# A change to a kernel

A Trainium2 kernel in raw Bass. Each change is traced through the code before it is run; then its result is given, and at the end why.

## The inputs

From the reference program:

~~~python
kernel_name = 'mk_perceiver_d1_seqx_r4_0b481d'
~~~

The reference program's inputs, by name, type and shape:

~~~text
x: float32 [4, 256, 256]
ctx_1024: float32 [4, 4096, 256]
mask_BxS2_bf1: bool [4, 4096]
L0_xattn_Wq: float32 [256, 1024]
L0_xattn_Wk: float32 [256, 1024]
L0_xattn_Wv: float32 [256, 1024]
L0_xattn_Wo: float32 [1024, 256]
L0_xattn_inv_temp: float32 [16]
L0_attn_rby: float32 [3]
L0_attn_Wq: float32 [256, 256]
L0_attn_bq: float32 [256]
L0_attn_Wk: float32 [256, 256]
L0_attn_bk: float32 [256]
L0_attn_Wv: float32 [256, 256]
L0_attn_bv: float32 [256]
L0_attn_Wo: float32 [256, 256]
L0_attn_bo: float32 [256]
L0_attn_ln_gamma: float32 [256]
L0_attn_ln_beta: float32 [256]
L0_ffn_w_gate: float32 [704, 256]
L0_ffn_w_up: float32 [704, 256]
L0_ffn_w_down: float32 [256, 704]
~~~

## The kernel

This version passes the check below. Parts that the changes do not touch are left out, as marked.

~~~python
import math
from contextlib import ExitStack
import numpy as np
import concourse.bass as bass
from concourse import mybir
F32 = mybir.dt.float32
F32R = mybir.dt.float32r
BF16 = mybir.dt.bfloat16
I32 = mybir.dt.int32
U8 = mybir.dt.uint8
U32 = mybir.dt.uint32
ALU = mybir.AluOpType
ACT = mybir.ActivationFunctionType
AX = mybir.AxisListType
RMAX = bass.bass_isa.ReduceOp.max
P = 128
B, T, DM = 4, 256, 256
S = 4096
H, D = 16, 64
TOPK = 32
NB = 2 * H // 2 // 2
PAIRS = B * NB
TT = T // P
CH = 1024
NC = S // CH
GRP = 128
NG = S // GRP
RUN = 512
RUNS = B * S // RUN
SLOW = 8 * NG
MASKED = -1.0e30
LOWEST = -3.0e38
EPS = 1e-5
WHOLE = (3,)
SPLIT = [c for c in range(NC) if c not in WHOLE]
PARTS = 1
assert 0 in SPLIT
def lows(tile, c):
    return len(SPLIT) * tile + SPLIT.index(c) + 1
def pair_schedule():
    behind = {(1, 0): ["V0"], (1, 2): ["V1"], (1, 3): ["V2"], (2, 0): ["V3"], (2, 1): ["K0"], (2, 2): ["QO"], (2, 3): ["K1"], (3, 0): ["K2"], (3, 2): ["OP"], (3, 3): ["K3"]}
    order = []
    for j in range(4):
        for c in range(NC):
            order += [("S", j, c), ("T", j, c)]
            for what in behind.get((j, c), []):
                order.append((what, 0, 0) if what in ("QO", "OP") else (what[0], int(what[1]), 0))
    return order
ORDER = pair_schedule()
USES = len(ORDER)
assert USES % 3 == 0
PROLOGUE = [("X", c, 0) for c in range(2)] + [("Q", 0, 0)] + [("K", n, 0) for n in range(NC)]
def uses_of(g):
    def there(use):
        kind, j, _ = use
        late = (kind == "T" and j < 2) or kind == "OP"
        if g == 0:
            return not late
        if g == PAIRS - 1:
            return kind != "K"
        if g == PAIRS:
            return late or kind == "QO"
        return True
# ... lines 64 to 68 left out
INDEX = {}
# ... lines 70 to 74 left out
PLACES = list(INDEX)
for _g in range(1, PAIRS - 1):
    assert all(INDEX[(_g, u)] == INDEX[(1, u)] + (_g - 1) * USES for u in ORDER)
def use_index(g, use):
    if isinstance(g, int):
        return INDEX[(g, use)]
    return g * USES + (INDEX[(1, use)] - USES)
def occupant(g, use):
    like = g if isinstance(g, int) else 2
    g0, before = PLACES[INDEX[(like, use)] - 3]
    return (g0 - like, before), g
def use_slot(g, use):
    return INDEX[(g if isinstance(g, int) else 1, use)] % 3
def build(nc, x, ctx_t, mask, w_pack, w_out, out, **later):
    with nc.sbuf_tensor("x_sb", [P, B * TT, DM], F32) as x_sb, nc.sbuf_tensor("ident", [P, P], F32) as ident:
        with ExitStack() as ctx:
            cross_attention(nc, ctx, x, ctx_t, mask, w_pack, w_out, x_sb, ident)
        with ExitStack() as ctx:
            self_attention_and_ffn(nc, ctx, x_sb, ident, out, **later)
def cross_attention(nc, ctx, x, ctx_t, mask, w_pack, w_out, x_sb, ident):
    def sb(name, shape, dt=F32):
        return ctx.enter_context(nc.sbuf_tensor(name, shape, dt))
    def psum(name, shape, dt=F32):
        return ctx.enter_context(nc.psum_tensor(name, shape, dt))
    def sem(name):
        return ctx.enter_context(nc.semaphore(name))
    WQ, WK, WT = 0, 4 * P, 6 * P
# ... lines 102 to 185 left out
    LOOPS = PAIRS // 2
    @block.sync
    def _(sp):
        def load_weights(p):
            sp.dma_start(weights[:], w_pack[p, :, 0:WT + 2]).then_inc(weights_in, 16)
        def load_weights_v(p):
            sp.dma_start(weights_v[:], w_pack[p, :, WT + 2:]).then_inc(weights_v_in, 16)
        def load_wo(g, parity, p):
            sp.dma_start(wo_sb[:, parity, :], w_out[p]).then_inc(wo_in[parity], 16)
        def load_ctx(b, n):
            sp.dma_start(ctx_sb[:, :, n * CH:(n + 1) * CH],
                         ctx_t[b, :, :, n * CH:(n + 1) * CH].rearrange("c p s -> p c s")).then_inc(ctx_in[n], 16)
        sp.dma_start(x_sb[:], x.rearrange("b (t p) c -> p (b t) c", p=P)).then_inc(x_in, 16)
        sp.dma_start(mask_u8, mask.rearrange("b (n k) -> (b n) k", k=RUN)).then_inc(mask_in, 16)
        load_weights(0)
        for n in range(NC):
            load_ctx(0, n)
        load_weights_v(0)
        load_wo(0, 0, 0)
        sp.wait_ge(ring_full, use_index(-1, ("K", NC - 1, 0)) + 1)
        load_weights(1)
        for k in range(PAIRS):
            if k % NB == NB - 1 and k + 1 < PAIRS:
                for n in range(NC):
                    sp.wait_ge(ring_full, use_index(k, ("V", n, 0)) + 1)
                    load_ctx((k + 1) // NB, n)
            if k + 1 < PAIRS:
                sp.wait_ge(ring_full, use_index(k, ("V", NC - 1, 0)) + 1)
                load_weights_v((k + 1) % NB)
            if k + 2 < PAIRS:
                sp.wait_ge(ring_full, use_index(k, ("K", NC - 1, 0)) + 1)
                load_weights((k + 2) % NB)
            if k + 1 < PAIRS:
                sp.wait_ge(ring_full, use_index(k, ORDER[-1]) + 1)
                load_wo(k + 1, (k + 1) % 2, (k + 1) % NB)
    @block.gpsimd
    def _(pool):
        pool.memset(ident[:], 0.0).then_inc(ident_step, 1)
        pool.memset(pick[:], 0.0).then_inc(ident_step, 1)
        pool.wait_ge(ident_step, 2)
# ... lines 226 to 235 left out
        def reduce_suspect(t):
            pool.wait_ge(suspect_sent, t + 1)
            pool.tensor_tensor(suspect_twice[:], suspect[:], suspect[:], ALU.add).then_inc(suspect_step, 1)
            pool.wait_ge(suspect_step, 1)
            pool.partition_all_reduce(suspect_all[:], suspect_twice[:], P, RMAX).then_inc(suspect_step, 1)
            pool.wait_ge(suspect_step, 2)
            pool.tensor_copy(suspect_int[:, 0:1], suspect_all[:]).then_inc(suspect_step, 1)
            pool.wait_ge(suspect_step, 3)
            pool.sem_clear(suspect_step)
            pool.sem_inc(suspect_ready, 1)
        def add_output(g, row):
            pool.wait_ge(ring_free, use_index(g + 1, ("OP", 0, 0)) + 1)
            pool.tensor_tensor(row, row, o_proj[:], ALU.add).then_inc(x_added, 1)
        def x_rows(g):
            if isinstance(g, int):
                b = g // NB
                return x_sb[:, b * TT:(b + 1) * TT, :]
            return x_sb[:, bass.ds((g // NB) * TT, TT), :]
        def addition(rows, c):
            pool.tensor_tensor(pool_waited[rows, c:c + 1], ident[rows, 0:1], ident[rows, 0:1], ALU.add)
        def split_keys(g, head, c, ready):
            rows = slice(head * D, (head + 1) * D)
# ... lines 258 to 268 left out
        def split_q(g, head, ready):
            pool.wait_ge(ring_free, ready + 1)
            addition(slice(0, P), NC)
            pool.tensor_scalar(q_high[:, head], q_both[:, head], 1.0, 1.0, ALU.mult, ALU.mult).then_inc(q_high_done, 1)
            pool.wait_ge(q_high_done, 2 * g + head + 1)
            pool.tensor_tensor(q_low[:, head], q_both[:, head], q_high[:, head].bitcast(F32), ALU.subtract)\
                .then_inc(q_split, 1)
            pool.wait_ge(q_split, 2 * g + head + 1)
# ... lines 277 to 324 left out
    def _(dve):
        steps = [0]
        def then(ins):
            steps[0] += 1
            ins.then_inc(ln_step, 1)
            dve.wait_ge(ln_step, steps[0])
        dve.memset(eps_col[:], EPS)
        dve.wait_ge(mask_in, 16)
        dve.tensor_scalar(counts, mask_u8, 0.5, None, ALU.is_lt, ALU.add, accum_out=missing[:])\
            .then_inc(missing_counted, 1)
        dve.wait_ge(ident_step, 3)
        dve.tensor_tensor(fold[:], ident[:, 0:D], ident[:, D:2 * D], ALU.add).then_inc(fold_ready, 1)
        dve.wait_ge(x_in, 16)
        for i in range(B * TT):
# ... lines 339 to 349 left out
        def group_tops(g, j, c):
            if c == 0 and not (isinstance(g, int) and g == 0 and j == 0):
                dve.wait_ge(suspect_sent, 4 * g + j)
            dve.wait_ge(ring_free, use_index(g, ("S", j, c)) + 1)
            dve.memset(waited[:, c:c + 1], 0.0)
            for k in range(c * (CH // GRP), (c + 1) * (CH // GRP)):
                last = dve.max(cand[:, 8 * k:8 * k + 8], scores[:, j % 2, k * GRP:(k + 1) * GRP])
            return last
# ... lines 358 to 360 left out
            def replaced(r):
                return dve.match_replace(cand_left[:], top[:, q, 8 * r - 8:8 * r], cand[:] if r == 1 else cand_left[:],
                                         LOWEST)
            def next_eight(r):
                return dve.max(top[:, q, 8 * r:8 * r + 8], cand_left[:])
# ... lines 366 to 398 left out
        def keep(t, q, c):
            dve.wait_ge(exp_done, 4 * t + c + 1)
            chunk = probs[:, q, c * CH:(c + 1) * CH]
            dve.scalar_tensor_tensor(out=chunk, in0=scores[:, q, c * CH:(c + 1) * CH],
                                     scalar=top[:, q, TOPK - 1:TOPK], in1=chunk, op0=ALU.is_ge, op1=ALU.mult,
                                     accum_out=part_sums[:, q, 1, c:c + 1]).then_inc(masked, 1)
        def sum_parts(t, q):
            dve.wait_ge(masked, 4 * t + NC)
            dve.tensor_reduce(row_sums[:, q, :], part_sums[:, q], AX.X, ALU.add).then_inc(sums_ready, 1)
        def divisor(t, q):
            dve.wait_ge(sums_ready, t + 1)
            dve.scalar_tensor_tensor(out=denom[:, q:q + 1], in0=row_sums[:, q, 0:1], scalar=1e-8,
                                     in1=row_sums[:, q, 1:2], op0=ALU.mult, op1=ALU.add).then_inc(denom_ready, 1)
        def inverse(t, q):
            dve.wait_ge(denom_ready, t + 1)
            dve.reciprocal(inv_denom[:, q:q + 1], denom[:, q:q + 1]).then_inc(norm_ready, 1)
        def low_turned(g, j, c):
            k = c % PARTS
            dve.wait_ge(ring_free, use_index(g, ("T", j, c)) + 1)
            dve.tensor_tensor(parts[:, k, 1, :], ring[use_slot(g, ("T", j, c))][:], parts[:, k, 0, :].bitcast(F32),
                              ALU.subtract).then_inc(turned_low, 1)
# ... lines 420 to 469 left out
    def _(act):
        act.wait_ge(ln_step, 2)
        act.activation(std, mean_var[:, :, 1:2], ACT.Sqrt, bias=eps_col[:]).then_inc(std_ready, 1)
        def copy(dst, src):
            return act.activation(dst, src, ACT.Copy)
        def take_q(slot):
            for head in range(2):
                ins = act.activation(q_both[:, head, :], ring[slot][:, head * T:(head + 1) * T], ACT.Copy,
                                     scale=weights[:, WT + head:WT + head + 1])
            return ins
        def take_kv(n, slot):
            return copy(keys[:, n * CH:(n + 1) * CH], ring[slot][:])
        for use in PROLOGUE:
# ... lines 483 to 492 left out
        def exponentials(t, q, c):
            if c == 0:
                act.wait_ge(max_ready, t + 1)
            act.activation(probs[:, q, c * CH:(c + 1) * CH], scores[:, q, c * CH:(c + 1) * CH], ACT.Exp,
                           bias=neg_max[:, q:q + 1], scale=float(D) ** -0.5,
                           accum_out=part_sums[:, q, 0, c:c + 1]).then_inc(exp_done, 1)
        def take_raw(t, j):
            act.wait_ge(pv_done, 4 * t + 4)
            copy(o_raw[:], o_acc[:, j % 2, :]).then_inc(raw_taken, 1)
        def take_output(t, j):
            head, half = j // 2, j % 2
            act.wait_ge(folded, t + 1)
            act.wait_ge(norm_ready, t + 1)
            act.activation(o_pair[:, half, head * D:(head + 1) * D], o_folded[:, j % 2, 0:D], ACT.Copy,
                           scale=inv_denom[:, j % 2:j % 2 + 1]).then_inc(o_read, 1)
        def pair(g, parity):
            first, last, left = (isinstance(g, int) and g == k for k in (0, PAIRS - 1, PAIRS))
            for use in (uses_of(g) if isinstance(g, int) else ORDER):
# ... lines 511 to 521 left out
                elif kind == "T":
                    if c in SPLIT and not (first and j == 2 and c < PARTS):
                        act.wait_ge(pv_done, 4 * (t - 2) + (c - PARTS + 1 if c >= PARTS else SPLIT[c - PARTS] - 3))
                    copy(parts[:, c % PARTS, 0, :] if c in SPLIT else probs[:, j % 2, c * CH:(c + 1) * CH],
                         ring[slot][:]).then_inc(ring_free, 1)
                elif kind in "KV":
                    if kind == "V":
                        act.wait_ge(keys_low, 8 if first else 8 * g + 4 + j + 1)
                    elif kind == "K":
                        act.wait_ge(v_low, 4 * g + j + 1)
# ... lines 532 to 559 left out
    def _(pe):
        def begin(g, use):
            index = use_index(g, use)
            if not (isinstance(index, int) and index < 3):
                pe.wait_ge(ring_free, index - 2)
                (g0, (kind, j, c)), at = occupant(g, use)
                if kind == "T" and c in SPLIT:
                    pe.wait_ge(turned_low, lows(4 * (at + g0) + j - 2, c))
        def turn_x(c, slot):
            for i in range(B * TT):
                last = pe.transpose(ring[slot][:, i * P:(i + 1) * P], xn[:, i, c * P:(c + 1) * P], ident[:])
            return last
        def project_q(g, slot):
            if isinstance(g, int):
                at = g // NB * T
            else:
                at = (g // NB) * T
            for head in range(2):
                for c in range(2):
                    w = WQ + (2 * c + head) * P
                    last = pe.matmul(ring[slot][:, head * T:(head + 1) * T],
                                     weights[:, w:w + P],
                                     xnT[:, c, bass.ds(at, T)], start=(c == 0), stop=(c == 1))
            return last
        def project_k(n, slot):
            for u in range(CH // 512):
                for c in range(2):
                    at = n * CH + u * 512
                    w = WK + c * P
                    last = pe.matmul(ring[slot][:, u * 512:(u + 1) * 512], weights[:, w:w + P],
                                     ctx_sb[:, c, at:at + 512], start=(c == 0), stop=(c == 1))
            return last
        def project_v(n, slot):
            for i in range(CH // P):
                for c in range(2):
                    at = n * CH + i * P
                    w = c * P
                    last = pe.matmul(ring[slot][:, i * P:(i + 1) * P], ctx_sb[:, c, at:at + P],
                                     weights_v[:, w:w + P], start=(c == 0), stop=(c == 1))
            return last
        def need_context(g, n):
            pe.wait_ge(ctx_in[n], (g // NB) * 16 + 16)
        pe.wait_ge(ident_step, 3)
        pe.wait_ge(xn_ready, 1)
        for use in PROLOGUE:
# ... lines 605 to 639 left out
        def add_parts(tile, j):
            pe.wait_ge(raw_taken, tile + 1)
            if not (isinstance(tile, int) and tile < 2):
                pe.wait_ge(o_read, tile - 1)
            for i in range(2):
                last = pe.matmul(o_folded[:, j % 2, 0:D], o_raw[:, i * P:(i + 1) * P], fold[:], start=(i == 0), stop=(i == 1))
            last.then_inc(folded, 1)
        def pair(g, i, parity, with_mask):
            first, last, left = (isinstance(g, int) and g == k for k in (0, PAIRS - 1, PAIRS))
            def last_chunk(j):
                multiply_values(4 * g + j - 3, (j - 3) % 4, NC - 1, g if j == 3 else g - 1,
                                use_index(g, ("T", j - 1, NC - 1)) if j else use_index(g - 1, ("T", 3, NC - 1)))
            for use in (uses_of(g) if isinstance(g, int) else ORDER):
# ... lines 653 to 663 left out
                if kind == "S":
                    head, half = j // 2, j % 2
                    b = g // NB
                    if half == 0:
                        pe.wait_ge(keys_low, 8 * g + (2 * c + head if first else 4 * head + c) + 1)
                    if half == 0 and c == 0:
                        pe.wait_ge(q_split, 2 * g + head + 1)
# ... lines 671 to 723 left out
        def all_pairs(with_mask):
            pair(0, 0, 0, with_mask)
            pair(1, 0, 1, with_mask)
            with pe.Fori(1, PAIRS // 2 - 1) as i:
                pair(2 * i, i, 0, with_mask)
                pair(2 * i + 1, i, 1, with_mask)
            pair(PAIRS - 2, PAIRS // 2 - 1, 0, with_mask)
            pair(PAIRS - 1, PAIRS // 2 - 1, 1, with_mask)
            pair(PAIRS, PAIRS // 2, 0, with_mask)
# ... lines 733 to 738 left out
I = 704
IT = -(-I // P)
FH, FD = 16, 16
FPAD = 32
QC = FH * FPAD // P
HG = 4
UNITS = TT * (FH // HG)
BLK = 16
PHASE = 0.1 * math.sin(2.0 * math.pi * 0.25)
OUT_EPS = 0.1 * math.sin(2.0 * math.pi * 0.5)
ROUND_HALF = 1.5 * 2.0 ** 22
ROUND_ONE = 1.5 * 2.0 ** 23
ROUND_TWO = 1.5 * 2.0 ** 24
TWO_PI_A = 6.28125
TWO_PI_B = float(np.float32(2.0 * math.pi - 6.28125))
TWO_PI_C = 2.0 * math.pi - 6.28125 - TWO_PI_B
PI_BELOW = 3.1415925
def head_of(u, h):
    return h * (FH // HG) + u % (FH // HG)
def self_attention_and_ffn(nc, ctx, x_sb, ident, out, sa_wq, sa_wk, sa_wv, sa_wo, sa_cols, sa_rows, rby, freqs, positions,
                           w_gate, w_up, w_down):
    def sb(name, shape, dt=F32):
        return ctx.enter_context(nc.sbuf_tensor(name, shape, dt))
    def psum(name, shape, dt=F32):
        return ctx.enter_context(nc.psum_tensor(name, shape, dt))
    def sem(name):
        return ctx.enter_context(nc.semaphore(name))
# ... lines 766 to 783 left out
    encoding = sb("encoding", [P, TT, DM])
    gate_in = sb("gate_in", [P, IT * DM])
    up_in = sb("up_in", [P, IT * DM])
    down_in = sb("down_in", [P, TT * I])
    gateT = sb("gateT", [P, 2, IT * P])
    upT = sb("upT", [P, 2, IT * P])
    downT = sb("downT", [P, IT, DM])
    WIDE = IT * DM
    qa = sb("qa", [P, WIDE])
    qb = sb("qb", [P, WIDE])
    qn = sb("qn", [P, WIDE])
    scale = sb("scale", [P, WIDE // BLK])
    inv_scale = sb("inv_scale", [P, WIDE // BLK])
    stats2 = sb("stats2", [P, TT, 6])
    mv2 = sb("mv2", [P, TT, 2])
# ... lines 799 to 808 left out
    inv_sums = sb("inv_sums", [P, TT, FH])
    eT_sb = sb("eT_sb", [P, 2, HG * TT * P])
    o_sb = sb("o_sb", [P, TT, DM])
    y_sb = sb("y_sb", [P, TT, DM])
    xf = sb("xf", [P, TT, DM])
    xfq = sb("xfq", [P, TT, DM])
    silu_sb = sb("silu_sb", [P, I])
    h_sb = sb("h_sb", [P, I])
    hq_sb = sb("hq_sb", [P, I])
    hT_sb = sb("hT_sb", [P, IT * P])
    x_out = sb("x_out", [P, TT, DM])
    logits = [psum(f"logits{i}", [P, HG * T]) for i in range(2)]
    eT_ps = psum("eT_ps", [P, HG * TT * P])
    o_ps = psum("o_ps", [P, 512])
    turn_ps = psum("turn_ps", [P, 512])
    consts_in = sem("consts_in")
    ffn_in = sem("ffn_in")
    prep_step = sem("prep_step")
    reduced_ready = sem("reduced_ready")
    encoding_ready = sem("encoding_ready")
    w_quant = sem("w_quant")
    w_turned = sem("w_turned")
    w_taken = sem("w_taken")
    dve_step = sem("dve_step")
    var_ready = sem("var_ready")
# ... lines 834 to 837 left out
    q_full, k_full, v_full = sem("q_full"), sem("k_full"), sem("v_full")
    q_taken, k_taken, v_taken = sem("q_taken"), sem("k_taken"), sem("v_taken")
    logits_full, top_ready, exp_ready = sem("logits_full"), sem("top_ready"), sem("exp_ready")
    eT_full, eT_taken, av_done = sem("eT_full"), sem("eT_taken"), sem("av_done")
    proj_full = sem("proj_full")
    gate_full, up_full, silu_ready = sem("gate_full"), sem("up_full"), sem("silu_ready")
    hq_ready, hT_full, hT_taken = sem("hq_ready"), sem("hT_full"), sem("hT_taken")
    down_full, row_done, out_done = sem("down_full"), sem("row_done"), [sem(f"out_done{i}") for i in range(TT)]
    block = ctx.enter_context(nc.Block())
    HALVES = [(0, 512), (512, I - 512)]
    def weight_turned(dst, n):
        if dst == 2:
            return downT[:, 2 * n:2 * n + 2, :].rearrange("p a c -> p (a c)")
        return (gateT, upT)[dst][:, n, :]
    WEIGHT_TURNS = [(0, 0), (0, 1), (1, 0), (1, 1), (2, 0), (2, 1), (2, 2)]
    @block.sync
    def _(sp):
        for dst, src in ((wq_sb, sa_wq), (wk_sb, sa_wk), (wv_sb, sa_wv), (wo2_sb, sa_wo), (cols, sa_cols),
                         (rows, sa_rows), (rby_sb, rby), (freqs_sb, freqs), (pos_sb, positions)):
            sp.dma_start(dst[:], src).then_inc(consts_in, 16)
        for dst, src in ((gate_in, w_gate), (up_in, w_up), (down_in, w_down)):
            sp.dma_start(dst[:], src).then_inc(ffn_in, 16)
        out_rows = out.rearrange("b (t p) c -> b p t c", p=P)
        with sp.Fori(0, B) as b:
            for half in range(TT):
                sp.wait_ge(row_done, b * TT + half + 1)
                sp.dma_start(out_rows[b, :, half, :], x_out[:, half, :]).then_inc(out_done[half], 16)
        for half in range(TT):
            sp.wait_ge(out_done[half], 16 * B)
    @block.vector
    def _(dve):
        class Chain:
            def __init__(self, sem):
                self.sem, self.n = sem, 0
            def __call__(self, ins):
                self.n += 1
                ins.then_inc(self.sem, 1)
                dve.wait_ge(self.sem, self.n)
            def restart(self):
                self.n += 1
                dve.memset(small[:], 0.0).then_inc(self.sem, 1)
                dve.wait_ge(self.sem, self.n)
                dve.sem_clear(self.sem)
        def quantise(link, dst, src, n):
            k = n // BLK
            blocks = src.rearrange("p (k e) -> p k e", e=BLK)
            def blocked(t):
                return t[:, 0:n].rearrange("p (k e) -> p k e", e=BLK)
            def spread(t):
                return t[:, 0:k].unsqueeze(2).broadcast_to((P, k, BLK))
            link(dve.tensor_reduce(scale[:, 0:k], blocks, AX.X, ALU.max, apply_absolute_value=True))
            link(dve.tensor_scalar(scale[:, 0:k], scale[:, 0:k], 1.0 / 6.0, 1e-12, ALU.mult, ALU.max))
            link(dve.reciprocal(inv_scale[:, 0:k], scale[:, 0:k]))
            link(dve.tensor_scalar(inv_scale[:, 0:k], inv_scale[:, 0:k], 1.0 - 2.0 ** -24, None, ALU.mult))
            link(dve.tensor_tensor(blocked(qn), blocks, spread(inv_scale), ALU.mult))
            link(dve.tensor_scalar(qn[:, 0:n].bitcast(U32), qn[:, 0:n].bitcast(U32), 0x7FFFFFFF, None,
                                   ALU.bitwise_and))
            link(dve.tensor_scalar(qa[:, 0:n], qn[:, 0:n], 2.0, ROUND_HALF, ALU.min, ALU.add))
            link(dve.tensor_scalar(qb[:, 0:n], qn[:, 0:n], 4.0, 2.0, ALU.min, ALU.max))
            link(dve.tensor_scalar(qb[:, 0:n], qb[:, 0:n], ROUND_ONE, ROUND_ONE + 2.0, ALU.add, ALU.subtract))
            link(dve.scalar_tensor_tensor(out=qa[:, 0:n], in0=qa[:, 0:n], scalar=ROUND_HALF, in1=qb[:, 0:n],
                                          op0=ALU.subtract, op1=ALU.add))
            link(dve.tensor_scalar(qn[:, 0:n], qn[:, 0:n], 4.0, ROUND_TWO, ALU.max, ALU.add))
            link(dve.scalar_tensor_tensor(out=qa[:, 0:n], in0=qn[:, 0:n], scalar=ROUND_TWO + 4.0, in1=qa[:, 0:n],
                                          op0=ALU.subtract, op1=ALU.add))
            link(dve.tensor_tensor(blocked(qa), blocked(qa), spread(scale), ALU.mult))
            return dve.scalar_tensor_tensor(out=dst.bitcast(U32), in0=src.bitcast(U32), scalar=0x80000000,
                                            in1=qa[:, 0:n].bitcast(U32), op0=ALU.bitwise_and, op1=ALU.bitwise_or)
        link = Chain(prep_step)
# ... lines 907 to 909 left out
        MUL, ADD = ALU.mult, ALU.add
        def weighted(dst, base, *terms):
            link(dve.memset(dst, base))
            for col, w in terms:
                link(dve.scalar_tensor_tensor(out=dst, in0=col, scalar=w, in1=dst, op0=MUL, op1=ADD))
        weighted(logit_scale[:], 1.0, (red, 0.1), (blue, 0.05), (yellow, 0.15))
        link(dve.tensor_scalar(logit_scale[:], logit_scale[:], FD ** -0.5, None, MUL))
        weighted(out_scale[:], 1.0, (yellow, OUT_EPS))
        weighted(gamma_scale[:], 1.0, (red, 0.1), (yellow, 0.05))
        weighted(eps2[:], 1.0, (blue, 0.1))
        link(dve.tensor_scalar(eps2[:], eps2[:], EPS, None, MUL))
        link(dve.tensor_scalar(rows[:, 2, :], rows[:, 2, :], gamma_scale[:], None, MUL))
        weighted(small[:], 1.0, (yellow, PHASE))
        link(dve.tensor_scalar(freqs_sb[:], freqs_sb[:], small[:], None, MUL))
        link(dve.reciprocal(freqs_sb[:], freqs_sb[:]))
        for half in range(TT):
            link(dve.tensor_scalar(angle[:, half, :], freqs_sb[:], pos_sb[:, half:half + 1], None, MUL))
        for c in range(2):
            link(dve.tensor_scalar(turns[:], angle[:], 0.5 / math.pi, 0.25 * c, MUL, ADD))
            link(dve.tensor_scalar(turns[:], turns[:], ROUND_ONE, ROUND_ONE, ADD, ALU.subtract))
            link(dve.scalar_tensor_tensor(out=reduced[:, c], in0=turns[:], scalar=-TWO_PI_A, in1=angle[:], op0=MUL, op1=ADD))
            for part in (TWO_PI_B, TWO_PI_C):
                link(dve.scalar_tensor_tensor(out=reduced[:, c], in0=turns[:], scalar=-part, in1=reduced[:, c],
                                              op0=MUL, op1=ADD))
            if c:
                link(dve.tensor_scalar(reduced[:, c], reduced[:, c], 0.5 * math.pi, None, ADD))
            link(dve.tensor_scalar(reduced[:, c], reduced[:, c], PI_BELOW, -PI_BELOW, ALU.min, ALU.max))
        dve.sem_inc(reduced_ready, 1)
        dve.wait_ge(ffn_in, 16 * 3)
        for t, n in ((gate_in, IT * DM), (up_in, IT * DM), (down_in, TT * I)):
            link(quantise(link, t[:, 0:n], t[:, 0:n], n))
            dve.sem_inc(w_quant, 1)
        dve.wait_ge(encoding_ready, 1)
        def normalise(link, dst, src, k, eps_ready=None):
            for half in range(TT):
                ins = dve.bn_stats(stats2[:, half, :], src[:, half, :])
            link(ins)
            for half in range(TT):
                ins = dve.bn_aggr(mv2[:, half, :], stats2[:, half, :])
            ins.then_inc(var_ready, 1)
            dve.wait_ge(std_done, k + 1)
            link(dve.reciprocal(rstd2[:], std2[:]))
            for half in range(TT):
                ins = dve.tensor_scalar(dst[:, half, :], src[:, half, :], mv2[:, half, 0:1], rstd2[:, half:half + 1],
                                        ALU.subtract, MUL)
            return ins
        def batch(b):
            link = Chain(dve_step)
            x_rows = x_sb[:, bass.ds(b * TT, TT), :]
            link(normalise(link, xq, x_rows, 3 * b))
            dve.tensor_tensor(xq[:], xq[:], encoding[:], ADD).then_inc(rows_ready, 1)
            dve.wait_ge(q_full, b + 1)
            for c in range(QC):
                ins = dve.tensor_scalar(q_sb[:, c, :], logits[0][:, c * T:(c + 1) * T], cols[:, 0, c:c + 1],
                                        logit_scale[:], ADD, MUL)
            ins.then_inc(q_taken, 1)
            dve.wait_ge(v_full, b + 1)
            dve.tensor_tensor(v2_sb[:], o_ps[:].rearrange("p (t c) -> p t c", c=DM),
                              rows[:, 0, :].unsqueeze(1).broadcast_to((P, TT, DM)), ADD).then_inc(v_taken, 1)
            def take_turned(u):
                dve.wait_ge(eT_full, b * UNITS + u + 1)
                if u >= 2:
                    dve.wait_ge(av_done, b * UNITS + u - 1)
                dve.tensor_copy(eT_sb[:, u % 2, :], eT_ps[:]).then_inc(eT_taken, 1)
            for u in range(UNITS):
                dve.wait_ge(logits_full, b * UNITS + u + 1)
                if u >= 2:
                    dve.wait_ge(exp_ready, b * UNITS + u - 1)
                dve.tensor_reduce(neg_top[:, u % 2, :], logits[u % 2][:].rearrange("p (h k) -> p h k", k=T), AX.X,
                                  ALU.max, negate=True).then_inc(top_ready, 1)
                if u >= 1:
                    take_turned(u - 1)
            take_turned(UNITS - 1)
            dve.wait_ge(exp_ready, (b + 1) * UNITS)
            link(dve.reciprocal(inv_sums[:], sums[:]))
            link(dve.tensor_scalar(inv_sums[:], inv_sums[:], out_scale[:], None, MUL))
            dve.wait_ge(av_done, (b + 1) * UNITS)
            dve.tensor_tensor(o_sb[:].rearrange("p t (h d) -> p (t h) d", d=FD), o_ps[:].rearrange("p (k d) -> p k d", d=FD),
                              inv_sums[:].rearrange("p t h -> p (t h)").unsqueeze(2).broadcast_to((P, TT * FH, FD)),
                              MUL).then_inc(rows_ready, 1)
            link(dve.tensor_tensor(xq[:], xq[:], rows[:, 1, :].unsqueeze(1).broadcast_to((P, TT, DM)), ADD))
            dve.wait_ge(proj_full, b + 1)
            link(dve.tensor_tensor(y_sb[:], eT_ps[:, 0:512].rearrange("p (t c) -> p t c", c=DM), xq[:], ADD))
            link(normalise(link, y_sb, y_sb, 3 * b + 1))
            link(dve.tensor_tensor(y_sb[:], y_sb[:], rows[:, 2, :].unsqueeze(1).broadcast_to((P, TT, DM)), MUL))
            link(dve.tensor_tensor(y_sb[:], y_sb[:], rows[:, 3, :].unsqueeze(1).broadcast_to((P, TT, DM)), ADD))
            link(dve.tensor_tensor(y_sb[:], y_sb[:], x_rows, ADD))
            link(normalise(link, xf, y_sb, 3 * b + 2))
            flat = "p t c -> p (t c)"
            quantise(link, xfq[:].rearrange(flat), xf[:].rearrange(flat), TT * DM).then_inc(rows_ready, 1)
            for half in range(TT):
                n = b * TT + half + 1
                dve.wait_ge(silu_ready, n)
                dve.wait_ge(up_full, n)
                link(dve.tensor_tensor(h_sb[:], silu_sb[:], logits[1][:, 0:I], MUL))
                quantise(link, hq_sb[:], h_sb[:], I).then_inc(hq_ready, 1)
                dve.wait_ge(down_full, n)
                if not isinstance(b, int):
                    dve.wait_ge(out_done[half], 16 * b)
                dve.tensor_tensor(x_out[:, half, :], o_ps[:, 0:DM], y_sb[:, half, :], ADD).then_inc(row_done, 1)
            link.restart()
        batch(0)
        with dve.Fori(1, B) as b:
            batch(b)
    @block.scalar
    def _(act):
        act.wait_ge(reduced_ready, 1)
        act.activation(encoding[:, :, 0:DM:2], reduced[:, 0], ACT.Sin)
        act.activation(encoding[:, :, 1:DM:2], reduced[:, 1], ACT.Sin).then_inc(encoding_ready, 1)
        for k, (dst, n) in enumerate(WEIGHT_TURNS):
            act.wait_ge(w_turned, k + 1)
            act.activation(weight_turned(dst, n), logits[k % 2][:, 0:IT * P] if dst < 2 else
                           logits[k % 2][:, 0:512], ACT.Copy).then_inc(w_taken, 1)
        def std(k, eps):
            act.wait_ge(var_ready, k + 1)
            act.activation(std2[:], mv2[:, :, 1], ACT.Sqrt, bias=eps[:]).then_inc(std_done, 1)
        def take_turned(k):
            act.wait_ge(turned_full, k + 1)
            act.activation(turned[:].rearrange("p c t -> p (c t)"), turn_ps[:], ACT.Copy).then_inc(turned_taken, 1)
        with act.Fori(0, B) as b:
            std(3 * b, eps1)
            take_turned(3 * b)
            act.wait_ge(k_full, b + 1)
            for c in range(QC):
                ins = act.activation(k_sb[:, c, :], logits[1][:, c * T:(c + 1) * T], ACT.Identity, bias=cols[:, 1, c:c + 1])
            ins.then_inc(k_taken, 1)
            for u in range(UNITS):
                act.wait_ge(top_ready, b * UNITS + u + 1)
                if u >= 2:
                    act.wait_ge(eT_full, b * UNITS + u - 1)
                for h in range(HG):
                    half, head = u // (FH // HG), head_of(u, h)
                    ins = act.activation(e_sb[:, u % 2, h, :], logits[u % 2][:, h * T:(h + 1) * T], ACT.Exp,
                                         bias=neg_top[:, u % 2, h:h + 1], accum_out=sums[:, half, head:head + 1])
                ins.then_inc(exp_ready, 1)
            take_turned(3 * b + 1)
            std(3 * b + 1, eps2)
            std(3 * b + 2, eps1)
            take_turned(3 * b + 2)
            for half in range(TT):
                n = b * TT + half + 1
                act.wait_ge(gate_full, n)
                act.activation(silu_sb[:], logits[0][:, 0:I], ACT.Silu).then_inc(silu_ready, 1)
                act.wait_ge(hT_full, n)
                act.activation(hT_sb[:, 0:5 * P], eT_ps[:, 0:5 * P], ACT.Copy)
                act.activation(hT_sb[0:I - 5 * P, 5 * P:6 * P], eT_ps[0:I - 5 * P, 5 * P:6 * P], ACT.Copy).then_inc(hT_taken, 1)
    @block.tensor
    def _(pe):
        for k, (dst, n) in enumerate(WEIGHT_TURNS):
            pe.wait_ge(w_quant, dst + 1)
            if k >= 2:
                pe.wait_ge(w_taken, k - 1)
            o = logits[k % 2]
            if dst < 2:
                src = (gate_in, up_in)[dst]
                for i in range(IT):
                    ins = pe.transpose(o[:, i * P:(i + 1) * P], src[:, i * DM + n * P:i * DM + (n + 1) * P], ident[:])
            else:
                for i in range(2):
                    kk = 2 * n + i
                    w = min(P, I - kk * P)
                    for r in range(TT):
                        ins = pe.transpose(o[0:w, i * DM + r * P:i * DM + (r + 1) * P],
                                           down_in[:, r * I + kk * P:r * I + kk * P + w], ident[:])
            ins.then_inc(w_turned, 1)
        pe.wait_ge(w_taken, len(WEIGHT_TURNS))
        def turn(k, src):
            pe.wait_ge(rows_ready, k + 1)
            for c in range(2):
                for half in range(TT):
                    at = c * T + half * P
                    ins = pe.transpose(turn_ps[:, at:at + P], src[:, half, c * P:(c + 1) * P], ident[:])
            ins.then_inc(turned_full, 1)
            pe.wait_ge(turned_taken, k + 1)
        def halves(half):
            return slice(half * P, (half + 1) * P)
        with pe.Fori(0, B) as b:
            turn(3 * b, xq)
            for w, o, full in ((wq_sb, logits[0], q_full), (wk_sb, logits[1], k_full)):
                for m in range(QC):
                    for c in range(2):
                        ins = pe.matmul(o[:, m * T:(m + 1) * T], w[:, c, m * P:(m + 1) * P], turned[:, c, :],
                                        start=(c == 0), stop=(c == 1))
                ins.then_inc(full, 1)
            for half in range(TT):
                for c in range(2):
                    ins = pe.matmul(o_ps[:, half * DM:(half + 1) * DM], turned[:, c, halves(half)], wv_sb[:, c, :],
                                    start=(c == 0), stop=(c == 1))
            ins.then_inc(v_full, 1)
            pe.wait_ge(q_taken, b + 1)
            pe.wait_ge(k_taken, b + 1)
            def values(u):
                pe.wait_ge(eT_taken, b * UNITS + u + 1)
                half = u // (FH // HG)
                for h in range(HG):
                    head = head_of(u, h)
                    for s in range(TT):
                        at = (h * TT + s) * P
                        ins = pe.matmul(o_ps[:, half * DM + head * FD:half * DM + (head + 1) * FD],
                                        eT_sb[:, u % 2, at:at + P], v2_sb[:, s, head * FD:(head + 1) * FD],
                                        start=(s == 0), stop=(s == TT - 1))
                ins.then_inc(av_done, 1)
            def turn_probs(u):
                pe.wait_ge(exp_ready, b * UNITS + u + 1)
                if u >= 1:
                    pe.wait_ge(eT_taken, b * UNITS + u)
                for h in range(HG):
                    for s in range(TT):
                        at = (h * TT + s) * P
                        ins = pe.transpose(eT_ps[:, at:at + P], e_sb[:, u % 2, h, s * P:(s + 1) * P], ident[:])
                ins.then_inc(eT_full, 1)
            for u in range(UNITS):
# ... lines 1122 to 1124 left out
                for h in range(HG):
                    head = head_of(u, h)
                    r = head * FPAD % P
                    ins = pe.matmul(logits[u % 2][:, h * T:(h + 1) * T], q_sb[r:r + FPAD, head * FPAD // P, halves(half)],
                                    k_sb[r:r + FPAD, head * FPAD // P, :], start=True, stop=True)
                ins.then_inc(logits_full, 1)
# ... lines 1131 to 1139 left out
            turn(3 * b + 1, o_sb)
            for half in range(TT):
                for c in range(2):
                    ins = pe.matmul(eT_ps[:, half * DM:(half + 1) * DM], turned[:, c, halves(half)], wo2_sb[:, c, :],
                                    start=(c == 0), stop=(c == 1))
            ins.then_inc(proj_full, 1)
            turn(3 * b + 2, xfq)
            for half in range(TT):
                n = b * TT + half + 1
                for w, o, full in ((gateT, logits[0], gate_full), (upT, logits[1], up_full)):
                    for at, width in HALVES:
                        for c in range(2):
                            ins = pe.matmul(o[:, at:at + width], turned[:, c, halves(half)], w[:, c, at:at + width],
                                            start=(c == 0), stop=(c == 1))
                    ins.then_inc(full, 1)
                pe.wait_ge(hq_ready, n)
                for i in range(IT):
                    w = min(P, I - i * P)
                    ins = pe.transpose(eT_ps[0:w, i * P:(i + 1) * P], hq_sb[:, i * P:i * P + w], ident[:])
                ins.then_inc(hT_full, 1)
                pe.wait_ge(hT_taken, n)
                for i in range(IT):
                    w = min(P, I - i * P)
                    ins = pe.matmul(o_ps[:, 0:DM], hT_sb[0:w, i * P:(i + 1) * P], downT[0:w, i, :],
                                    start=(i == 0), stop=(i == IT - 1))
                ins.then_inc(down_full, 1)
                pe.wait_ge(row_done, n)
def kernel(**inputs):
    import concourse.bacc as _bacc
    from concourse.bass_utils import run_bass_kernel_spmd as _run
    a = {k: np.asarray(v) for k, v in inputs.items()}
    half = P // 2
    def pair_columns(w):
        return w.reshape(2, P, NB, P).transpose(2, 1, 0, 3).reshape(NB, P, 2 * P)
    def rows_of(w):
        return w.reshape(-1, P, w.shape[1]).transpose(1, 0, 2)
    def padded_heads(w):
        w = w.reshape(FH, FD, -1)
        return np.concatenate([w, np.zeros((FH, FPAD - FD, w.shape[2]), w.dtype)], axis=1).reshape(FH * FPAD, -1)
    def across(v):
        return np.broadcast_to(v[None, ...], (P,) + v.shape)
    def padded_rows(w):
        return np.concatenate([w, np.zeros((IT * P - I, w.shape[1]), w.dtype)], axis=0)
    freqs = np.power(np.float32(10000.0), (2.0 * np.arange(0, DM, 2, dtype=np.float32) / DM).astype(np.float32))
    def twice(w):
        w = w.reshape(2, P, NB, 2, 1, half).transpose(2, 1, 0, 3, 4, 5)
        return np.broadcast_to(w, w.shape[:4] + (2, half)).reshape(NB, P, 4 * P)
    temps = np.broadcast_to(a["L0_xattn_inv_temp"].reshape(NB, 1, 2), (NB, P, 2))
    arrays = {
        "x": a["x"],
        "ctx_t": a["ctx_1024"].transpose(0, 2, 1).reshape(B, 2, P, S),
        "mask": a["mask_BxS2_bf1"].view(np.uint8),
        "w_pack": np.concatenate([twice(a["L0_xattn_Wq"]), pair_columns(a["L0_xattn_Wk"]), temps,
                                  pair_columns(a["L0_xattn_Wv"])], axis=2),
        "w_out": a["L0_xattn_Wo"].reshape(NB, P, DM),
        "sa_wq": rows_of(padded_heads(a["L0_attn_Wq"]).T),
        "sa_wk": rows_of(padded_heads(a["L0_attn_Wk"]).T),
        "sa_wv": rows_of(a["L0_attn_Wv"].T),
        "sa_wo": rows_of(a["L0_attn_Wo"].T),
        "sa_cols": np.stack([padded_heads(a[f"L0_attn_b{n}"][:, None]).reshape(QC, P).T for n in "qk"], axis=1),
        "sa_rows": across(np.stack([a["L0_attn_bv"], a["L0_attn_bo"], a["L0_attn_ln_gamma"], a["L0_attn_ln_beta"]])),
        "rby": across(a["L0_attn_rby"]),
        "freqs": across(freqs.astype(np.float32)),
        "positions": np.arange(T, dtype=np.float32).reshape(TT, P).T,
        "w_gate": rows_of(padded_rows(a["L0_ffn_w_gate"])).reshape(P, IT * DM),
        "w_up": rows_of(padded_rows(a["L0_ffn_w_up"])).reshape(P, IT * DM),
        "w_down": rows_of(a["L0_ffn_w_down"]).reshape(P, TT * I),
    }
    nc = _bacc.Bacc("TRN2", target_bir_lowering=False, num_devices=1, dynamic_dma_scratch_size=1024)
    aps = {}
    arrays = {k: np.ascontiguousarray(v) for k, v in arrays.items()}
    for name, v in arrays.items():
        aps[name] = nc.dram_tensor(name, v.shape, mybir.dt.from_np(v.dtype), kind="ExternalInput").ap()
    out = nc.dram_tensor("out", (B, T, DM), F32, kind="ExternalOutput").ap()
    build(nc, out=out, **aps)
    r = _run(nc, [arrays], core_ids=[0])
    return r.results[0]["out"]
~~~

## The check

Each version is built for the chip and then run in the instruction-level simulator with its race detector on. The run must end, and the outputs must be finite and agree with the reference within bounds. A version can fail by a data race, a semaphore race, a deadlock, NaN or inf, wrong values, a read of memory that it has not written, or a refusal by the build. The simulator fills memory that was never written with NaN and refuses most reads of bytes that still belong to an earlier tile. The race detector takes semaphore waits and drains, with what follows from them, as order. Queue order serves between TensorE's matmuls and transposes, except in the row-tile case below; on another engine it does not order a compute instruction's write after an earlier compute instruction's read, whatever the distance. It also counts as data races, when nothing orders them, two engines on one PSUM bank and 32-partition quadrant, reads included; two matmuls from different row tiles of one tiling mode into one bank and quadrant; and two Pool instructions in which different Q7 cores both read or both write the same 16 partitions, the cores being counted from each operand's start partition. A wait on an engine's compute instruction covers its earlier compute instructions. Most reads of SBUF or PSUM bytes last written under another tensor's name are refused, padding included.

## Change 1, to the kernel above

~~~diff
--- before.py
+++ after.py
@@ -812,10 +812,10 @@
     y_sb = sb("y_sb", [P, TT, DM])
     xf = sb("xf", [P, TT, DM])
     xfq = sb("xfq", [P, TT, DM])
-    silu_sb = sb("silu_sb", [P, I])
+    silu_sb = sb("silu_sb", [P, TT, I])
     h_sb = sb("h_sb", [P, I])
-    hq_sb = sb("hq_sb", [P, I])
-    hT_sb = sb("hT_sb", [P, IT * P])
+    hq_sb = sb("hq_sb", [P, TT, I])
+    hT_sb = sb("hT_sb", [P, TT, IT * P])
     x_out = sb("x_out", [P, TT, DM])
     logits = [psum(f"logits{i}", [P, HG * T]) for i in range(2)]
     eT_ps = psum("eT_ps", [P, HG * TT * P])
@@ -841,6 +841,7 @@
     eT_full, eT_taken, av_done = sem("eT_full"), sem("eT_taken"), sem("av_done")
     proj_full = sem("proj_full")
     gate_full, up_full, silu_ready = sem("gate_full"), sem("up_full"), sem("silu_ready")
+    h_done = sem("h_done")
     hq_ready, hT_full, hT_taken = sem("hq_ready"), sem("hT_full"), sem("hT_taken")
     down_full, row_done, out_done = sem("down_full"), sem("row_done"), [sem(f"out_done{i}") for i in range(TT)]
     block = ctx.enter_context(nc.Block())
@@ -935,11 +936,14 @@
                 link(dve.tensor_scalar(reduced[:, c], reduced[:, c], 0.5 * math.pi, None, ADD))
             link(dve.tensor_scalar(reduced[:, c], reduced[:, c], PI_BELOW, -PI_BELOW, ALU.min, ALU.max))
         dve.sem_inc(reduced_ready, 1)
-        dve.wait_ge(ffn_in, 16 * 3)
-        for t, n in ((gate_in, IT * DM), (up_in, IT * DM), (down_in, TT * I)):
-            link(quantise(link, t[:, 0:n], t[:, 0:n], n))
-            dve.sem_inc(w_quant, 1)
-        dve.wait_ge(encoding_ready, 1)
+        def quantise_weights(link, k):
+            t = (gate_in, up_in, down_in)[k // 3]
+            blocks = (TT * I if k // 3 == 2 else IT * DM) // BLK
+            start, end = (blocks * i // 3 * BLK for i in (k % 3, k % 3 + 1))
+            dve.wait_ge(ffn_in, 16 * 3)
+            link(quantise(link, t[:, start:end], t[:, start:end], end - start))
+            if k % 3 == 2:
+                dve.sem_inc(w_quant, 1)
         def normalise(link, dst, src, k, eps_ready=None):
             for half in range(TT):
                 ins = dve.bn_stats(stats2[:, half, :], src[:, half, :])
@@ -955,9 +959,14 @@
             return ins
         def batch(b):
             link = Chain(dve_step)
+            first = isinstance(b, int)
             x_rows = x_sb[:, bass.ds(b * TT, TT), :]
             link(normalise(link, xq, x_rows, 3 * b))
+            if first:
+                dve.wait_ge(encoding_ready, 1)
             dve.tensor_tensor(xq[:], xq[:], encoding[:], ADD).then_inc(rows_ready, 1)
+            if first:
+                quantise_weights(link, 0)
             dve.wait_ge(q_full, b + 1)
             for c in range(QC):
                 ins = dve.tensor_scalar(q_sb[:, c, :], logits[0][:, c * T:(c + 1) * T], cols[:, 0, c:c + 1],
@@ -979,6 +988,8 @@
                                   ALU.max, negate=True).then_inc(top_ready, 1)
                 if u >= 1:
                     take_turned(u - 1)
+                if first:
+                    quantise_weights(link, u + 1)
             take_turned(UNITS - 1)
             dve.wait_ge(exp_ready, (b + 1) * UNITS)
             link(dve.reciprocal(inv_sums[:], sums[:]))
@@ -1001,12 +1012,16 @@
                 n = b * TT + half + 1
                 dve.wait_ge(silu_ready, n)
                 dve.wait_ge(up_full, n)
-                link(dve.tensor_tensor(h_sb[:], silu_sb[:], logits[1][:, 0:I], MUL))
-                quantise(link, hq_sb[:], h_sb[:], I).then_inc(hq_ready, 1)
-                dve.wait_ge(down_full, n)
-                if not isinstance(b, int):
+                dve.tensor_tensor(h_sb[:], silu_sb[:, half, :], logits[1][:, 0:I], MUL).then_inc(h_done, 1)
+                dve.wait_ge(h_done, n)
+                link(quantise(link, hq_sb[:, half, :], h_sb[:], I))
+                dve.sem_inc(hq_ready, 1)
+            for half in range(TT):
+                dve.wait_ge(down_full, b * TT + half + 1)
+                if not first:
                     dve.wait_ge(out_done[half], 16 * b)
-                dve.tensor_tensor(x_out[:, half, :], o_ps[:, 0:DM], y_sb[:, half, :], ADD).then_inc(row_done, 1)
+                dve.tensor_tensor(x_out[:, half, :], o_ps[:, half * DM:(half + 1) * DM], y_sb[:, half, :], ADD)\
+                    .then_inc(row_done, 1)
             link.restart()
         batch(0)
         with dve.Fori(1, B) as b:
@@ -1016,17 +1031,20 @@
         act.wait_ge(reduced_ready, 1)
         act.activation(encoding[:, :, 0:DM:2], reduced[:, 0], ACT.Sin)
         act.activation(encoding[:, :, 1:DM:2], reduced[:, 1], ACT.Sin).then_inc(encoding_ready, 1)
-        for k, (dst, n) in enumerate(WEIGHT_TURNS):
-            act.wait_ge(w_turned, k + 1)
-            act.activation(weight_turned(dst, n), logits[k % 2][:, 0:IT * P] if dst < 2 else
-                           logits[k % 2][:, 0:512], ACT.Copy).then_inc(w_taken, 1)
+        def take_weights(*steps):
+            for k in steps:
+                dst, n = WEIGHT_TURNS[k]
+                act.wait_ge(w_turned, k + 1)
+                act.activation(weight_turned(dst, n), logits[k % 2][:, 0:IT * P] if dst < 2 else
+                               logits[k % 2][:, 0:512], ACT.Copy).then_inc(w_taken, 1)
         def std(k, eps):
             act.wait_ge(var_ready, k + 1)
             act.activation(std2[:], mv2[:, :, 1], ACT.Sqrt, bias=eps[:]).then_inc(std_done, 1)
         def take_turned(k):
             act.wait_ge(turned_full, k + 1)
             act.activation(turned[:].rearrange("p c t -> p (c t)"), turn_ps[:], ACT.Copy).then_inc(turned_taken, 1)
-        with act.Fori(0, B) as b:
+        def batch(b):
+            first = isinstance(b, int)
             std(3 * b, eps1)
             take_turned(3 * b)
             act.wait_ge(k_full, b + 1)
@@ -1043,36 +1061,48 @@
                                          bias=neg_top[:, u % 2, h:h + 1], accum_out=sums[:, half, head:head + 1])
                 ins.then_inc(exp_ready, 1)
             take_turned(3 * b + 1)
+            if first:
+                take_weights(0)
             std(3 * b + 1, eps2)
+            if first:
+                take_weights(1, 2, 3)
             std(3 * b + 2, eps1)
+            if first:
+                take_weights(4, 5, 6)
             take_turned(3 * b + 2)
             for half in range(TT):
                 n = b * TT + half + 1
                 act.wait_ge(gate_full, n)
-                act.activation(silu_sb[:], logits[0][:, 0:I], ACT.Silu).then_inc(silu_ready, 1)
-                act.wait_ge(hT_full, n)
-                act.activation(hT_sb[:, 0:5 * P], eT_ps[:, 0:5 * P], ACT.Copy)
-                act.activation(hT_sb[0:I - 5 * P, 5 * P:6 * P], eT_ps[0:I - 5 * P, 5 * P:6 * P], ACT.Copy).then_inc(hT_taken, 1)
+                act.activation(silu_sb[:, half, :], logits[0][:, 0:I], ACT.Silu).then_inc(silu_ready, 1)
+            for half in range(TT):
+                act.wait_ge(hT_full, b * TT + half + 1)
+                act.activation(hT_sb[:, half, 0:5 * P], eT_ps[:, 0:5 * P], ACT.Copy)
+                act.activation(hT_sb[0:I - 5 * P, half, 5 * P:6 * P], eT_ps[0:I - 5 * P, 5 * P:6 * P],
+                               ACT.Copy).then_inc(hT_taken, 1)
+        batch(0)
+        with act.Fori(1, B) as b:
+            batch(b)
     @block.tensor
     def _(pe):
-        for k, (dst, n) in enumerate(WEIGHT_TURNS):
-            pe.wait_ge(w_quant, dst + 1)
-            if k >= 2:
-                pe.wait_ge(w_taken, k - 1)
-            o = logits[k % 2]
-            if dst < 2:
-                src = (gate_in, up_in)[dst]
-                for i in range(IT):
-                    ins = pe.transpose(o[:, i * P:(i + 1) * P], src[:, i * DM + n * P:i * DM + (n + 1) * P], ident[:])
-            else:
-                for i in range(2):
-                    kk = 2 * n + i
-                    w = min(P, I - kk * P)
-                    for r in range(TT):
-                        ins = pe.transpose(o[0:w, i * DM + r * P:i * DM + (r + 1) * P],
-                                           down_in[:, r * I + kk * P:r * I + kk * P + w], ident[:])
-            ins.then_inc(w_turned, 1)
-        pe.wait_ge(w_taken, len(WEIGHT_TURNS))
+        def turn_weights():
+            for k, (dst, n) in enumerate(WEIGHT_TURNS):
+                pe.wait_ge(w_quant, dst + 1)
+                if k >= 2:
+                    pe.wait_ge(w_taken, k - 1)
+                o = logits[k % 2]
+                if dst < 2:
+                    src = (gate_in, up_in)[dst]
+                    for i in range(IT):
+                        ins = pe.transpose(o[:, i * P:(i + 1) * P], src[:, i * DM + n * P:i * DM + (n + 1) * P], ident[:])
+                else:
+                    for i in range(2):
+                        kk = 2 * n + i
+                        w = min(P, I - kk * P)
+                        for r in range(TT):
+                            ins = pe.transpose(o[0:w, i * DM + r * P:i * DM + (r + 1) * P],
+                                               down_in[:, r * I + kk * P:r * I + kk * P + w], ident[:])
+                ins.then_inc(w_turned, 1)
+            pe.wait_ge(w_taken, len(WEIGHT_TURNS))
         def turn(k, src):
             pe.wait_ge(rows_ready, k + 1)
             for c in range(2):
@@ -1083,7 +1113,7 @@
             pe.wait_ge(turned_taken, k + 1)
         def halves(half):
             return slice(half * P, (half + 1) * P)
-        with pe.Fori(0, B) as b:
+        def attention(b):
             turn(3 * b, xq)
             for w, o, full in ((wq_sb, logits[0], q_full), (wk_sb, logits[1], k_full)):
                 for m in range(QC):
@@ -1143,27 +1173,38 @@
                     ins = pe.matmul(eT_ps[:, half * DM:(half + 1) * DM], turned[:, c, halves(half)], wo2_sb[:, c, :],
                                     start=(c == 0), stop=(c == 1))
             ins.then_inc(proj_full, 1)
+        def feed_forward(b):
             turn(3 * b + 2, xfq)
             for half in range(TT):
                 n = b * TT + half + 1
+                if half:
+                    pe.wait_ge(h_done, n - 1)
                 for w, o, full in ((gateT, logits[0], gate_full), (upT, logits[1], up_full)):
                     for at, width in HALVES:
                         for c in range(2):
                             ins = pe.matmul(o[:, at:at + width], turned[:, c, halves(half)], w[:, c, at:at + width],
                                             start=(c == 0), stop=(c == 1))
                     ins.then_inc(full, 1)
+            for half in range(TT):
+                n = b * TT + half + 1
                 pe.wait_ge(hq_ready, n)
                 for i in range(IT):
                     w = min(P, I - i * P)
-                    ins = pe.transpose(eT_ps[0:w, i * P:(i + 1) * P], hq_sb[:, i * P:i * P + w], ident[:])
+                    ins = pe.transpose(eT_ps[0:w, i * P:(i + 1) * P], hq_sb[:, half, i * P:i * P + w], ident[:])
                 ins.then_inc(hT_full, 1)
                 pe.wait_ge(hT_taken, n)
                 for i in range(IT):
                     w = min(P, I - i * P)
-                    ins = pe.matmul(o_ps[:, 0:DM], hT_sb[0:w, i * P:(i + 1) * P], downT[0:w, i, :],
-                                    start=(i == 0), stop=(i == IT - 1))
+                    ins = pe.matmul(o_ps[:, half * DM:(half + 1) * DM], hT_sb[0:w, half, i * P:(i + 1) * P],
+                                    downT[0:w, i, :], start=(i == 0), stop=(i == IT - 1))
                 ins.then_inc(down_full, 1)
-                pe.wait_ge(row_done, n)
+            pe.wait_ge(row_done, (b + 1) * TT)
+        attention(0)
+        turn_weights()
+        feed_forward(0)
+        with pe.Fori(1, B) as b:
+            attention(b)
+            feed_forward(b)
 def kernel(**inputs):
     import concourse.bacc as _bacc
     from concourse.bass_utils import run_bass_kernel_spmd as _run
~~~

### Trace

1. The hunks in order.
- `silu_sb`, `hq_sb`, `hT_sb` gain a `TT` axis; new semaphore `h_done`.
- DVE: weight quantisation becomes `quantise_weights(link, k)`, k = 0..8, on `gate_in`, `up_in`, `down_in`, scratch `qa/qb/qn/scale`, `w_quant`; the `encoding_ready` wait moves into `batch(0)`.
- DVE: the FFN loop is split; `h_done`, `hq_ready` by `sem_inc`, read of `o_ps[:, half*DM:...]`.
- ACT: `take_weights` moves into a peeled `batch(0)`; the Silu loop and `hT` loop are split.
- PE: `turn_weights()` runs between `attention(0)` and `feed_forward(0)`; new `h_done` wait; the `row_done` wait moves to the end.

2. Slices. UNITS = 2·4 = 8, so k = 0 and u+1 = 1..8 give nine calls. Gate and up: 1536/16 = 96 blocks; `96 * i // 3 * 16` = 0, 512, 1024, 1536. Down: 1408/16 = 88 blocks; 0, 29·16 = 464, 58·16 = 928, 1408. All cuts fall on 16-element blocks and cover each tensor once. `w_quant` reaches 1, 2, 3 at k = 2, 5, 8, each after `link(quantise(...))` has waited for the last write. The values match the old whole-tensor form.

3. Scratch reuse on DVE. Every `quantise_weights` ends in `link`, so the next write of `scale` follows a wait. The `xfq` quantise ends in `.then_inc(rows_ready, 1)` without a link and reads `qa`. The next `qa` write is in the half-0 quantise, behind `dve.wait_ge(silu_ready, n)`, which follows `gate_full`, which follows PE's `rows_ready` wait in `turn(3b+2)`. Ordered. Half 1's write of `h_sb` follows `link(quantise(link, hq_sb[:, half, :], h_sb[:], I))`, the last reader of `h_sb`. The quantise's first read of `h_sb` follows `dve.wait_ge(h_done, n)`. Both closed.

4. The `dve_step` chain. `batch(0)` now counts 9·14 more links; `link.restart()` waits for the full count and clears. The loop body builds its own `Chain` from 0. Only DVE uses it. The `encoding` read stays behind `encoding_ready`; later batches follow it.

5. Does `turn_weights` overwrite `logits` under a reader? The readers are DVE's `tensor_reduce` and ACT's Exp for u = 6, 7. PE has passed `turn(1, o_sb)`: `rows_ready >= 2`, raised by DVE's `o_sb` multiply, which follows `dve.wait_ge(exp_ready, 8)`. That covers all Exp reads, and a wait on the multiply covers DVE's earlier reduces. Meanwhile DVE reads `eT_ps`, a different tensor. For k >= 2, `w_taken >= k-1` frees the slot.

6. Is there a cycle in batch 0? ACT order: `take_turned(1)`, weights 0, `std(1)`, weights 1–3, `std(2)`, weights 4–6, `take_turned(2)`.
- `w_quant` = 3 is raised inside DVE's u loop, before `rows_ready` 2, so PE's waits are already met.
- PE issues `proj_full` 1, then turns k = 0, 1; k = 2 needs `w_taken >= 1`, given by weights 0; k = 3 needs `w_taken >= 2`, after `std(1)`.
- `std(1)` needs `var_ready >= 2`, which DVE raises after `proj_full >= 1`, already issued.
- Weights 1, 2, 3 give `w_taken` 2, 3, 4, releasing k = 3, 4, 5. `std(2)` needs `var_ready >= 3`, which depends only on `std_done >= 2`.
- k = 6 needs `w_taken >= 5`, from weights 4. `w_taken` ends at 7 and PE enters `turn(2, xfq)` on `rows_ready >= 3`.
No cycle. The PE attention loop has lines left out at 1122–1124 and 1131–1139; nothing is assumed of them.

7. Copy k = 6 reads `logits[0][:, 0:512]`, while the transpose for kk = 5 has w = 704−640 = 64 and writes only partitions 0–63 of columns 256–511. Who wrote partitions 64–127? Turns k = 0, 2 (columns 0–767) and k = 4, under the same name. The down matmul reads `downT[0:w, i, :]`, so the stale rows stay unused.

8. Gate and up, half 1 (n = 2; last batch n = 8). PE rewrites `logits[0]` and `logits[1]` after `pe.wait_ge(h_done, n - 1)`. `h_done` 1 comes from the multiply that reads `logits[1]`, issued after `silu_ready >= 1`, the Silu that read `logits[0]`. Both readers are done. `h_done` counts two per batch, matching n. For half 0, batch 0 is behind `w_taken >= 7`; later batches are behind `rows_ready` as in step 5. The next batch's Q projection into `logits` follows `row_done >= 2(b+1)`, which covers `h_done` and both Silus.

9. `eT_ps` and `hT_sb`. Half 1's transposes follow `pe.wait_ge(hT_taken, 1)` from half 0, so ACT's reads are finished. `hT_sb[:, half]` is rewritten in the next batch behind `hT_full`, a later PE instruction than the down matmuls. `hq_ready` by `sem_inc` follows the link wait. ACT's order Silu 0, Silu 1, copies 0, copies 1 meets PE's order gate 0, gate 1, transposes 0, 1 without a cycle. SBUF grows by 2816 + 2816 + 3072 = 8704 bytes per partition; the total cannot be formed from the printed lines.

10. `o_ps`. It is `psum("o_ps", [P, 512])` in fp32: 2048 bytes per partition. The Trainium skill, "PSUM — Partial Sum Buffer", gives a bank as 2 KiB and states that two engines on one bank and quadrant collide even at disjoint columns. PSUM use is 2+2+2+1+1 = 8 banks of 2 KiB, the whole 16 KiB. `project`-style matmuls write `o_ps[:, 0:256]` and `o_ps[:, 256:512]`; with every tensor a multiple of 2 KiB filling all 16 KiB, `o_ps` is exactly one bank.
- Half 0: PE writes columns 0–255, `down_full` = 1. DVE passes `dve.wait_ge(down_full, 1)` and reads `o_ps[:, 0:256]`, raising `row_done` 1.
- Half 1: PE waits `hq_ready >= 2`, `hT_taken >= 2`, then writes columns 256–511, all 128 partitions.
Is DVE's read ordered with those matmuls? `hq_ready` 2 is raised before DVE's second loop, so it covers nothing of that read. `hT_taken` 2 follows `hT_full` 2, a PE-and-ACT chain only. The old `pe.wait_ge(row_done, n)` between halves is gone; the new `row_done >= 2` stands after both. In the other direction, the read waits only for `down_full >= 1`, not 2. A DVE read and a TensorE write share one bank and all four quadrants with no order between them.

11. Values in that bank. Half 1's `start=True` clears bits, not data, and half 0's group is complete in PE order, so the sums themselves stay right.

12. Weighing. Steps 2 to 9 close on printed lines: no deadlock, no unwritten read, no semaphore miscount. A space refusal would come earlier but is only possible. The missing order in step 10 is structural and first met in batch 0, between the read for `x_out[:, 0, :]` and half 1's down matmuls. Timing alone may keep them apart, but no wait does. The forecast is a PSUM bank conflict on `o_ps`, reported as a data race.

Verdict before the run: it fails with a data race (chance of passing: 8 in 100).

### Result

The version failed with a data race.

~~~text
PsumBankConflict: PSUM bank conflict (core 0): PE WRITE(o_ps) and the earlier DVE READ(o_ps) both use PSUM bank 6, partitions 0-31, and nothing orders them: the earlier instruction is DVE instruction #7324 and engine PE is only synchronized with DVE instructions through #7323.
Prior Instruction I-14488 : DVE TensorTensor wait:S[down_full]>=1 out=[dt.float32@x_out_set:[[512, 128], [1, 256]]] in=[dt.float32@o_ps_set:[[512, 128], [1, 256]], dt.float32@y_sb_set:[[512, 128], [1, 256]]] op=AluOpType.add  update:S[row_done]++1
Current Instruction I-15286 :  PE Matmult wait:S[hT_taken]>=2 out=[dt.float32@o_ps_set+256:[[512, 128], [1, 256]]] in=[dt.float32@downT_set:[[1536, 128], [1, 256]], dt.float32@hT_sb_set+768:[[1536, 128], [1, 128]]] start_tensor_calc=True stop_tensor_calc=False tile_size=(128, 128) tile_position=(0, 0) 
~~~

## Trying a fix

Step 10 found it. DVE TensorTensor I-14488, past down_full >= 1, reads columns 0-255 of o_ps; PE Matmult I-15286, past hT_taken >= 2, writes from column 256 in the same bank 6. The read needs order with half 1's matmuls: waiting for both down_full counts supplies it without restoring PE's row_done wait between halves.

~~~diff
--- before.py
+++ after.py
@@ -1018,5 +1018,5 @@
                 dve.sem_inc(hq_ready, 1)
             for half in range(TT):
-                dve.wait_ge(down_full, b * TT + half + 1)
+                dve.wait_ge(down_full, (b + 1) * TT)
                 if not first:
                     dve.wait_ge(out_done[half], 16 * b)
~~~

Both output reads now follow every down matmul of their batch, and PE still waits for row_done >= (b + 1) * TT before the next batch writes o_ps. No cycle arises: half 1's matmuls need hq_ready and hT_taken, both raised without DVE's second loop. The counts and space are unchanged. The remaining risk is another fault that this early stop hid, in the later part of batch 0 or in the loops; the printed waits show none. Chance of passing: 90 in 100.

The patched version passed the check.

The passing run confirms that the race on `o_ps` is gone and that no later fault was hidden behind it; the patched version was not run on a chip. The patch cures the fault: both reads stand behind both halves' down matmuls. It gives up the overlap of half 0's output addition with half 1's transposes and down matmuls, and keeps the rest of the change. The printed lines leave another mend open, which was not run: a PE wait for `row_done >= b * TT + 1` between half 1's transposes and its down matmuls orders the same pair the other way round.

## Why change 1 failed

Order is owed per bank and quadrant, not per address: the Trainium skill, "PSUM — Partial Sum Buffer", has two engines collide there even at disjoint columns. Before the change, PE's `row_done` wait after each half protected these lines. On a chip, overlapping accesses raise `PSUM_COLLISION` and colliding reads mostly return wrong data (not run).

The trace in hindsight. Step 10 decided it and holds: it named the pair of accesses and the moved wait before the run. Step 6 flagged left-out lines of the attention loop and did not rest on them; of PE's attention code, step 5 relied only on the printed `turn(3 * b + 1, o_sb)`. The result settles the space doubt of steps 9 and 12: the build accepted the extra 8704 bytes per partition. The patched version differs from the failing one in a single wait, and its pass agrees with steps 2 to 9 in the simulator.

To carry over. When a wait between loop trips is moved out and the trips get separate column ranges of one PSUM tensor, compute whether those ranges share a 2 KiB bank on the same 32-partition quadrants. If they do, one trip's evacuation and the next trip's matmuls still need an order that semaphore waits give, directly or through other engines, in one direction or the other; or they need separate banks or quadrants.
